# A change to a kernel

A Trainium2 kernel in raw Bass. Each change is traced through the code before it is run; then its result is given, and at the end why.

## The inputs

From the reference program:

~~~python
kernel_name = 'mk_macaron_d1_jaxref_r8_eb19ef'
_drawn_inputs = setup_inputs
def setup_inputs(seed: int=0):
    np.random.seed(seed)
    _w = jnp.asarray
    def _L0_attn_setup():
        import jax, jax.numpy as jnp
        import numpy as np
        B, T, C, H = (4, 256, 128, 16)
        D = C // H
        SCALE = float(np.sqrt(C / H))
        key = jax.random.key(seed)
        ks = jax.random.split(key, 6)
        s = 0.02
        return {'X': jax.random.normal(ks[0], (B, T, C), dtype=jnp.float32), 'Wq': jax.random.normal(ks[1], (C, C), dtype=jnp.float32) * s, 'Wk': jax.random.normal(ks[2], (C, C), dtype=jnp.float32) * s, 'Wv': jax.random.normal(ks[3], (C, C), dtype=jnp.float32) * s, 'Wo': jax.random.normal(ks[4], (C, C), dtype=jnp.float32) * s, 'bo': jax.random.normal(ks[5], (C,), dtype=jnp.float32) * s}
    _L0_attn_in = _L0_attn_setup()
    def _L0_ffn_setup():
        import jax, jax.numpy as jnp
        import numpy as np
        BLOCK = 16
        _GRID = jnp.array([0.0, 0.5, 1.0, 1.5, 2.0, 3.0, 4.0, 6.0], dtype=jnp.float32)
        _MID = jnp.array([0.25, 0.75, 1.25, 1.75, 2.5, 3.5, 5.0], dtype=jnp.float32)
        def fp4_quant_dequant(x):
            shape = x.shape
            xb = x.reshape(shape[:-1] + (shape[-1] // BLOCK, BLOCK))
            scale = jnp.max(jnp.abs(xb), axis=-1, keepdims=True) / 6.0
            scale = jnp.maximum(scale, jnp.float32(1e-12))
            xn = xb / scale
            idx = jnp.searchsorted(_MID, jnp.abs(xn))
            q = _GRID[idx] * jnp.sign(xn) * scale
            return q.reshape(shape)
        def fp4_linear(x, w):
            xq = fp4_quant_dequant(x)
            wq = fp4_quant_dequant(w)
            return jnp.einsum('bsk,nk->bsn', xq, wq)
        key = jax.random.key(seed)
        k1, k2, k3, k4 = jax.random.split(key, 4)
        H, I = (128, 352)
        x = jax.random.normal(k1, (4, 512, H), dtype=jnp.float32)
        w_gate = jax.random.normal(k2, (I, H), dtype=jnp.float32) * 0.02
        w_up = jax.random.normal(k3, (I, H), dtype=jnp.float32) * 0.02
        w_down = jax.random.normal(k4, (H, I), dtype=jnp.float32) * 0.02
        return {'x': x, 'w_gate': w_gate, 'w_up': w_up, 'w_down': w_down}
    _L0_ffn_in = _L0_ffn_setup()
    _d = {'L0_attn_X': _L0_attn_in['X'], 'L0_attn_Wq': _L0_attn_in['Wq'], 'L0_attn_Wk': _L0_attn_in['Wk'], 'L0_attn_Wv': _L0_attn_in['Wv'], 'L0_attn_Wo': _L0_attn_in['Wo'], 'L0_attn_bo': _L0_attn_in['bo'], 'L0_ffn_w_gate': _L0_ffn_in['w_gate'], 'L0_ffn_w_up': _L0_ffn_in['w_up'], 'L0_ffn_w_down': _L0_ffn_in['w_down']}
    _x0 = _d['L0_attn_X']
    _d['L0_attn_X'] = jax.random.normal(jax.random.fold_in(jax.random.key(seed), 1), (16, 256, 128), dtype=_x0.dtype)
    del _x0
    return _d
def setup_inputs(seed=0):
    import zlib
    import numpy as np
    out = dict(_drawn_inputs(seed))
    spreads = {}
    factors = {'L0_attn_Wq': 8.0,
     'L0_attn_Wk': 8.0,
     'L0_attn_Wv': 7.223,
     'L0_attn_Wo': 7.073,
     'L0_ffn_w_gate': 5.66,
     'L0_ffn_w_up': 5.501,
     'L0_ffn_w_down': 5.522}
    for name, (base, spread) in spreads.items():
        noise = np.random.default_rng([zlib.crc32(name.encode()), seed]).standard_normal(out[name].shape)
        drawn = base * np.exp(spread * noise) if base else spread * noise
        out[name] = jnp.asarray(drawn.astype(out[name].dtype))
    for name, factor in factors.items():
        out[name] = (out[name] * factor).astype(out[name].dtype)
    return out
~~~

## The kernel

This version passes the check below. Parts that the changes do not touch are left out, as marked.

~~~python
from contextlib import ExitStack
import numpy as np
import concourse.bass as bass
from concourse import mybir
F32 = mybir.dt.float32
BF16 = mybir.dt.bfloat16
I16 = mybir.dt.int16
ALU = mybir.AluOpType
ACT = mybir.ActivationFunctionType
AX_X = mybir.AxisListType.X
P = 128
T = 256
NT = T // P
H = 16
D = 8
BLOCK = 16
# ... lines 17 to 22 stand in the diff
SROWS = QROWS + NM_PARTS
MASK_RUN = 5
MASK_ROWS = -(-T // MASK_RUN)
MASK_POWER = 25
ROWS = SROWS + MASK_ROWS
VW = 32
SLOT = VW // 2
# ... lines 30 to 46 left out
)) for step in steps.split()}
# ... lines 48 to 54 left out
ALONE = FFN_LAG["hq"] - FFN_LAG["xq"]
LAST_ORDER = "hT0 dn0 hT1 dn1".split()
HALF_STEPS = 9
ATT_LAG = {step: lag for lag, steps in enumerate((
    "lnS lnA lnE",
# ... lines 60 to 74 stand in the diff
OT_TURNS = 2
# ... lines 76 to 81 stand in the diff
NM_BUSY = {0: 8, 1: 5}
FFN_TURN = " ".join(f"f.{step}" for step in FFN_ORDER)
WARM = """
f.hT0 f.xT lnN f.hT1 f.xq f.gu0 xT xTc f.lnV f.gu1 qk c1 third f.hq f.h0 f.h1 lnS lnA split lnE f.xr f.lnS f.dn0 f.hr f.lnN f.dn1 v c2 stack
"""
FIRST_SCORES = """
third f.hT0 f.xT lnN f.hT1 f.xq f.gu0 xT xTc f.gu1 qk c1 f.dn0 f.dn1 f.hq f.h0 f.h1 split f.hr f.xr v c2 stack
# ... lines 89 to 100 stand in the diff
"""
SECOND_GATES = "f.xT f.xq f.gu0 oT0 f.gu1 f.hq n0 f.xr f.h0 f.h1 f.hr f.lnN f.xa"
THIRD_GATES = "f.hs f.xT f.xq f.gu0 oT1 f.gu1 f.hq n1"
THIRD_PRODUCTS = "f.xr f.h0 f.h1 f.hr f.lnN f.xa yT"
FOURTH_GATES = "f.hs f.hT0 f.xT f.hT1 f.xq f.gu0 yTc f.gu1 wo f.dn0 f.hq wa"
FOURTH_PRODUCTS = "f.xr f.h0 sS f.h1 sA sE f.lnN f.xa f.hr f.dn1"
ATT_TO_FFN = [(0, 16, FULL.replace("ST4", "f.lnN f.xa ST4")), (1, 17, FULL.replace("ST4", "f.lnN f.xa ST4")), (None, 18, FULL), (None, 19, FULL),
              (1, 20, LAST_PROBS), (2, 20, LAST_RESIDUAL), (2, 21, LAST_VALUES), (3, 22, SECOND_GATES),
              (4, 22, THIRD_GATES), (None, 21, "sS sA sE"), (4, 22, THIRD_PRODUCTS), (5, 22, FOURTH_GATES), (5, 22, FOURTH_PRODUCTS)]
VECTOR_COPIES = {"oc0": (14, 15), "oc1": (14,), "yTc": (13, 14), "f.xT": (0,)}
WOVEN_THIRDS = 3
BEHIND_EXPS = 12
# ... lines 113 to 123 stand in the diff
SERIES.update({f"AV{g}": ("AV", g, GROUPS) for g in range(GROUPS)})
def count(step, b):
    name, n, length = SERIES[step]
    return name, length * b + n + 1
def bank_user_before(step, it, batches):
    at = ATT_ORDER.index(step)
    users = [s for s in ATT_ORDER if ATT_BANK.get(s) == ATT_BANK[step]]
    earlier = [s for s in users if ATT_ORDER.index(s) < at][::-1]
    later = [s for s in users if ATT_ORDER.index(s) >= at][::-1]
    if not isinstance(it, int):
# ... lines 134 to 143 stand in the diff
    return isinstance(b, int) and (b, c) in TAIL
def scores_taken_before(bank, b, c):
    k = TAIL.index((b, c))
    earlier = [n for n in range(k) if TAIL_BANKS[n] == bank]
    if earlier:
# ... lines 149 to 157 left out
    return isinstance(b, int) and b in VECTOR_COPIES[step]
def wait_apart(eng, semaphore, n, passed):
    eng.wait_ge(semaphore, n)
    if not isinstance(n, int):
        eng.sem_inc(passed, 1)
class Pipeline:
    def __init__(self, order, lag, unroll, batches, steps, end=None):
        self.order, self.lag, self.unroll, self.batches, self.steps = order, lag, unroll, batches, steps
# ... lines 166 to 177 left out
        for it in its:
# ... lines 179 to 183 left out
def all_phases(eng, ffn1, att, ffn2, last, done=0):
# ... lines 185 to 204 left out
        for it in {turn[n] for turn in turns} - {None}:
            for step, lag in pipeline.lag.items():
                assert (pipeline is ffn, it, step) in woven or not 0 <= it - lag < pipeline.batches, (it, step)
def macaron_kernel(nc, X, Wq, Wk, Wv, Wo, bo, Wg, Wu, Wd, out):
    NB, _, C = X.shape
# ... lines 210 to 220 left out
    with ctx:
        def sb(name, shape, dt=F32, home=ctx):
            return home.enter_context(nc.sbuf_tensor(name, shape, dt))
        def sem(name):
            return ctx.enter_context(nc.semaphore(name))
        x_all = sb("x_all", [P, NB, NT, C])
        ident = sb("ident", [P, P])
        ident_bf = sb("ident_bf", [P, P], BF16)
# ... lines 229 to 251 left out
        class NormBuffers:
            def __init__(self, n, turns, kept=1):
# ... lines 254 to 263 left out
                self.shift_ready = sem(f"{n}_shift_ready")
                self.out_ready = sem(f"{n}_out_ready")
# ... lines 266 to 282 left out
        aln = NormBuffers("aln", 1)
        gln = NormBuffers("gln", 0, NB)
        a_xT = sb("a_xT", [P, XT_TURNS, T])
        qk_rest = sb("qk_rest", [P, 2 * T])
        qk_parts = sb("qk_parts", [P, PART_TURNS, PARTS, 2 * T], BF16)
# ... lines 288 to 300 stand in the diff
        q_dram = nc.dram_tensor("q_parts", (ATT_UNROLL, PARTS, D, H, T), BF16, kind="Internal").ap()
        k_dram = nc.dram_tensor("k_parts", (ATT_UNROLL, 2 * PARTS - 1, D, H, T), BF16, kind="Internal").ap()
        banks = [ctx.enter_context(nc.psum_tensor(f"bank{i}", [P, 512], F32)) for i in range(8)]
        s0, s1, s2, st0, st1, ot0, at0, at1 = banks
        att_ps = {"s0": s0, "s1": s1, "s2": s2, "st0": st0, "st1": st1, "ot0": ot0, "at0": at0, "at1": at1}
# ... lines 306 to 315 left out
        x_loaded = [sem(f"x_loaded{i}") for i in range(len(X_CHUNKS))]
        w_cleared, w_loaded, wd_loaded, wa_loaded, bias_loaded = (
            sem("w_cleared"), sem("w_loaded"), sem("wd_loaded"), sem("wa_loaded"), sem("bias_loaded"))
        v_cleared = sem("v_cleared")
        wqk_ready, consts, ones_ready, ones_stacked = sem("wqk_ready"), sem("consts"), sem("ones_ready"), sem("ones_stacked")
        mask_q_ready, mask_k_ready, masks_stacked = sem("mask_q_ready"), sem("mask_k_ready"), sem("masks_stacked")
        wT_filled, wT_read = sem("wT_filled"), sem("wT_read")
        h_half_ready, x_amax_ready = sem("h_half_ready"), sem("x_amax_ready")
        f_sum_ready, f_squares_ready, f_var_ready = sem("f_sum_ready"), sem("f_squares_ready"), sem("f_var_ready")
        f_xT_filled, f_xT_read = sem("f_xT_filled"), sem("f_xT_read")
        gu_filled = [sem(f"gu{j}_filled") for j in range(NT)]
        silu_ready = [sem(f"gu{j}_silu_ready") for j in range(NT)]
        h_ready = [sem(f"gu{j}_h_ready") for j in range(NT)]
        hT_filled = [sem(f"hT{j}_filled") for j in range(NT)]
        hT_read = [sem(f"hT{j}_read") for j in range(NT)]
        dn_filled, x_ready = sem("dn_filled"), sem("x_ready")
        series = sorted({name for name, _, _ in SERIES.values()})
        filled = {k: sem(f"{k}_filled") for k in series}
        taken = {k: sem(f"{k}_taken") for k in series}
# ... lines 335 to 341 stand in the diff
        last_dn = (st1, ot0)
        def halved(base, b):
            return base and isinstance(b, int) and b == LAST
        def alone(b):
            return isinstance(b, int) and b + ALONE >= NB
        passed_act = sem("passed_act")
        passed_sp, passed_pool, passed_dve, passed_pe = sem("passed_sp"), sem("passed_pool"), sem("passed_dve"), sem("passed_pe")
        CONSTS = 8
        block = ctx.enter_context(nc.Block())
        @block.sync
        def _(sp):
            def load_x(n):
                lo, hi = X_CHUNKS[n]
                sp.dma_start(x_all[:, lo:hi], x_dram[:, lo:hi]).then_inc(x_loaded[n], 16)
            load_x(0)
            raw = w_raw[:, :].rearrange("p (t c) -> p t c", c=P)
            for n, w in ((0, Wg), (KT, Wu)):
                sp.dma_start(raw[:, n:n + KT - 1, :], w[0:(KT - 1) * P, :].rearrange("(t p) c -> p t c", p=P)).then_inc(w_loaded, 16)
                sp.dma_start(raw[0:KLAST, n + KT - 1, :], w[(KT - 1) * P:I, :]).then_inc(w_loaded, 16)
            load_x(1)
            sp.dma_start(w_raw[:, wn_gu:wn_gu + I], Wd).then_inc(wd_loaded, 16)
            load_x(2)
            for n, w in enumerate((Wq, Wk, Wv, Wo)):
                sp.dma_start(wqkvo[:, n, :], w).then_inc(wa_loaded, 16)
# ... lines 366 to 371 left out
            sp.wait_ge(ones_ready, 1)
            sp.dma_start(k_stack[QROWS:SROWS, :, :, :].rearrange("p s h t -> p (s h) t"),
                         ones[:, :].unsqueeze(1).to_broadcast([NM_PARTS, ATT_UNROLL * H, T])).then_inc(ones_stacked, 16)
            for stack, rows, ready, steps in ((q_stack, mask_q, mask_q_ready, MASK_RUN + 1), (k_stack, mask_k, mask_k_ready, MASK_RUN + 2)):
                sp.wait_ge(ready, steps)
                sp.dma_start(stack[SROWS:ROWS, :, :, :].rearrange("p s h t -> p (s h) t"),
                             rows[:, :].unsqueeze(1).to_broadcast([MASK_ROWS, ATT_UNROLL * H, T])).then_inc(masks_stacked, 16)
            def stack(b, s, it):
                wait_apart(sp, parts3_ready, b + 1, passed_sp)
                if not first(b, 1):
                    wait_apart(sp, stacks_loaded, 16 * N_LOADED * b, passed_sp)
# ... lines 383 to 385 left out
                wait_apart(sp, parts_stored, 16 * N_STORED * (b + 1), passed_sp)
                if not first(b, ATT_UNROLL):
                    wait_apart(sp, filled["ST"], CHUNKS * (b - ATT_UNROLL + 1), passed_sp)
                part = D * H * T
                for stack, parts, apart in ((q_stack, q_dram[s], 0), (k_stack, k_dram[s], part)):
                    turns = bass.AP(parts.tensor, parts.offset, [[H * T, PARTS * D], [apart, PARTS], [1, H * T]])
                    sp.dma_start(stack[0:QROWS, s], turns).then_inc(stacks_loaded, 16)
                width = HG * P
# ... lines 394 to 405 stand in the diff
            with sp.Fori(0, LAST, 1) as b:
                wait_apart(sp, x_ready, b + NB + 1, passed_sp)
                sp.dma_start(out_dram[:, b, :, :], x_all[:, b, :, :]).then_inc(stored, 16)
            for j in range(NT):
                sp.wait_ge(last_x, j + 1)
                sp.dma_start(out_dram[:, LAST, j, :], x_all[:, LAST, j, :]).then_inc(stored, 16)
            sp.wait_ge(stored, 16 * (LAST + NT))
        @block.gpsimd
        def _(pool):
# ... lines 415 to 418 left out
            nc.gpsimd.memset(ident_bf[:, :], 0.0).then_inc(consts, 1)
# ... lines 420 to 425 left out
            def inverse_std(ln, n):
                pool.wait_ge(ln.step, LNSTEPS * (n + 1))
                nc.gpsimd.tensor_tensor(ln.mean_neg[:, :], ln.mv[:, :, 0], minus_one[:, :], ALU.mult).then_inc(ln.mean_neg_ready, 1)
                at = n
                if ln.kept == 1:
                    at = 0
# ... lines 432 to 500 left out
            def bias(b, s, it):
                pool.wait_ge(aln.out_ready, NT * (b + 1))
                nc.gpsimd.tensor_tensor(x_all[:, b, :, :], x_all[:, b, :, :], bias2[:, :, :], ALU.add).then_inc(bias_added, 1)
            def mask(c):
                r = c % 3
                heads, stride = (2, T) if r < 2 else (HG, P)
                def f(b, s, it):
                    wait_apart(pool, taken["ST"], CHUNKS * b + c + 1, passed_pool)
                    v = probs[:, c, :].rearrange("p (h q) -> p h q", q=stride)[:, :, 0:P]
                    nc.gpsimd.affine_select(out=v, in_=v, compare_op=ALU.is_ge, fill=0.0, base=0,
                                            pattern=[[0, heads], [1, P]], channel_multiplier=-1).then_inc(masked, 1)
# ... lines 512 to 540 left out
        def _(act):
            def norm_apply(ln, by, turn, n, b, out_used):
# ... lines 543 to 545 left out
                at = 0 if by.kept == 1 else b
# ... lines 547 to 591 left out
                    def f(b, s, it):
                        act.wait_ge(gu_filled[j], b + base + 1)
                        if base or not first(b, 1):
                            act.wait_ge(h_ready[j], b + base)
                        nc.scalar.activation(f_silu[:, j, :], ps.gate[j][:, 0:I], ACT.Silu).then_inc(silu_ready[j], 1)
                    return f
                def h_copy(j):
                    def f(b, s, it):
                        act.wait_ge(hT_filled[j], b + base + 1)
                        if base or not first(b, 1):
                            act.wait_ge(dn_filled, b + base)
                        cols = slice(P * j, P * j + P)
                        nc.scalar.copy(f_hT[:, 0:KT - 1, cols],
                                       ps.hT[:, 0:(KT - 1) * P].rearrange("p (t c) -> p t c", c=P)).then_inc(hT_read[j], 1)
                        nc.scalar.copy(f_hT[0:KLAST, KT - 1, cols], ps.hT[0:KLAST, (KT - 1) * P:KT * P]).then_inc(hT_read[j], 1)
# ... lines 607 to 614 left out
            def wait_filled(step, b):
                k, n = count(step, b)
                act.wait_ge(filled[k], n)
                return att_ps[ATT_BANK[step]], taken[k]
            def a_norm(b, s, it):
                norm_apply(aln, aln, 0, b, b, (filled["xT"], b) if not first(b, 1) else None)
            def a_x_copy(b, s, it):
                ps, done = wait_filled("xT", b)
                if not first(b, XT_TURNS):
                    act.wait_ge(filled["v"], b - XT_TURNS + 1)
                nc.scalar.copy(a_xT[:, s % XT_TURNS, :], ps[:, 0:T]).then_inc(done, 1)
            def first_parts(b, s, it):
                ps, _ = wait_filled("qk", b)
                if not first(b, PART_TURNS):
                    act.wait_ge(parts_stored, 16 * N_STORED * (b - PART_TURNS + 1))
                nc.scalar.copy(qk_parts[:, s % PART_TURNS, 0, :], ps[:, :]).then_inc(parts1_ready, 1)
            def second_parts(b, s, it):
                act.wait_ge(taken["qk"], b + 1)
                nc.scalar.copy(qk_parts[:, s % PART_TURNS, 1, :], qk_rest[:, :]).then_inc(parts2_ready, 1)
            def v_copy(b, s, it):
                ps, done = wait_filled("v", b)
                if first(b, 1):
                    act.wait_ge(consts, CONSTS)
                if not first(b, ATT_UNROLL):
# ... lines 639 to 649 stand in the diff
                    ps, done = wait_filled(f"ST{c}", b)
                    if in_tail(c, b):
                        ps = att_ps[TAIL_BANKS[TAIL.index((b, c))]]
                    if not first(b, 1):
                        act.wait_ge(filled["AV"], GROUPS * (b - 1) + g + 1)
                    nc.scalar.activation(probs[:, c, :], ps[:, :], ACT.Exp, scale=SCALE).then_inc(done, 1)
                return f
            def o_copy(pair):
                def f(b, s, it):
                    if copied_by_vector(f"oc{pair}", b):
                        return
                    act.wait_ge(filled["AV"], GROUPS * b + 2 * pair + 2)
                    if not first(b, OT_TURNS):
                        act.wait_ge(filled["oT"], NT * (b - OT_TURNS + 1))
                    nc.scalar.copy(oT[:, s % OT_TURNS, pair, :], att_ps[AV_BANK][:, 0:T]).then_inc(taken["AV"], 1)
                return f
            def y_copy(b, s, it):
                if copied_by_vector("yTc", b):
                    return
                ps, done = wait_filled("yT", b)
                if not first(b, 1):
                    act.wait_ge(filled["wo"], b)
                nc.scalar.copy(yT[:, :], ps[:, 0:T]).then_inc(done, 1)
# ... lines 673 to 675 left out
            ffn1.peeled([0, 1, 2])
            act.wait_ge(wT_filled, 1)
            for n in range(2):
                nc.scalar.copy(wguT[:, n, :], banks[n][:, 0:I]).then_inc(wT_read, 1)
            ffn1.peeled([3, 4])
# ... lines 681 to 687 stand in the diff
                def f():
                    act.wait_ge(last_filled, j + 1)
                    nc.scalar.copy(x_all[:, LAST, j, :], last_dn[j][:, 0:C]).then_inc(last_x, 1)
                return f
            last = {f"hT{j}": lambda j=j: ffn2.steps[f"hT{j}"](LAST, LAST % FFN_UNROLL, ffn2.stop - 1) for j in range(NT)}
# ... lines 693 to 695 left out
        def _(dve):
# ... lines 697 to 699 left out
            def quantise(*jobs, x_with_amax=None):
# ... lines 701 to 704 left out
                for q, s, n, src, released, ready in jobs:
                    if q is not x_with_amax:
                        for source in ready:
                            dve.wait_ge(*source)
                        nc.vector.tensor_reduce(q.amax[:, :], blocks(q, src), AX_X, ALU.max, apply_absolute_value=True).then_inc(q.step, 1)
# ... lines 710 to 726 left out
                for q, s, n, src, released, ready in jobs:
                    wait(q, n, 4)
                    upper = q.normed[:, :].bitcast(I16).rearrange("p (n two) -> p n two", two=2)[:, :, 1]
# ... lines 730 to 754 left out
            def norm_variance(ln, n):
                dve.wait_ge(ln.step, LNSTEPS * n + 2 * NT)
                nc.vector.tensor_scalar(ln.var_eps[:, :], ln.mv[:, :, 1], EPS, None, ALU.add).then_inc(ln.step, 1)
# ... lines 758 to 771 left out
            def quantise_half(j, s):
# ... lines 773 to 789 left out
                upper = q.normed[:, cols].bitcast(I16).rearrange("p (n two) -> p n two", two=2)[:, :, 1]
# ... lines 791 to 840 left out
                    def f(b, s, it):
                        n = b + base
                        dve.wait_ge(silu_ready[j], n + 1)
                        if base or not first(b, 1):
                            dve.wait_ge(hquant.step, QSTEPS * (n - 1) + NORMED)
                        nc.vector.tensor_tensor(f_h[:, j, :], f_silu[:, j, :], ps.up[j][:, 0:I], ALU.mult).then_inc(h_ready[j], 1)
# ... lines 847 to 863 left out
            def wait_filled(step, b):
                k, n = count(step, b)
                dve.wait_ge(filled[k], n)
                return att_ps[ATT_BANK[step]], taken[k]
# ... lines 868 to 870 left out
            def rest(b, s, it):
                dve.wait_ge(parts1_ready, b + 1)
                if not first(b, 1):
                    dve.wait_ge(parts3_ready, b)
                nc.vector.tensor_tensor(qk_rest[:, :], att_ps[ATT_BANK["qk"]][:, :], qk_parts[:, s % PART_TURNS, 0, :],
                                        ALU.subtract).then_inc(taken["qk"], 1)
            def row_max(c):
# ... lines 878 to 892 stand in the diff
                    v = ps[:, 0:H * SLOT].rearrange("p (h w) -> p h w", w=SLOT)
                    if not first(b, 1):
                        dve.wait_ge(filled["yT"], b)
                    nc.vector.reciprocal(row_inv[:, j, :], v[:, :, D]).then_inc(inv_ready, 1)
                    dve.wait_ge(inv_ready, NT * b + j + 1)
                    nc.vector.tensor_tensor(y[:, j, :].rearrange("p (h d) -> p h d", d=D), v[:, :, 0:D],
                                            row_inv[:, j, :].unsqueeze(2).to_broadcast([P, H, D]), ALU.mult).then_inc(done, 1)
                return f
            def wo_add(b, s, it):
                ps, done = wait_filled("wo", b)
# ... lines 903 to 905 left out
            def o_copy(pair):
                def f(b, s, it):
                    if copied_by_vector(f"oc{pair}", b):
                        dve.wait_ge(filled["AV"], GROUPS * b + 2 * pair + 2)
                        dve.wait_ge(filled["oT"], NT * (b - OT_TURNS + 1))
                        nc.vector.tensor_copy(oT[:, s % OT_TURNS, pair, :], att_ps[AV_BANK][:, 0:T]).then_inc(taken["AV"], 1)
                return f
            def y_copy(b, s, it):
                if copied_by_vector("yTc", b):
                    ps, done = wait_filled("yT", b)
                    dve.wait_ge(filled["wo"], b)
                    nc.vector.tensor_copy(yT[:, :], ps[:, 0:T]).then_inc(done, 1)
            def out_stats(b, s, it):
                wait_apart(dve, taken["wo"], b + 1, passed_dve)
                norm_stats(gln, b, b)
# ... lines 921 to 927 stand in the diff
            all_phases(dve, ffn1, Pipeline(ATT_ORDER, ATT_LAG, ATT_UNROLL, NB, steps), ffn2, {})
        @block.tensor
        def _(pe):
            def keep_busy(bank, times):
                for _ in range(times):
                    nc.tensor.matmul(bank[:, :], zeros_bf[:, 0, :], zeros_bf[:, :, :].rearrange("p h k -> p (h k)"), start=True, stop=True)
# ... lines 934 to 949 left out
                    last = nc.tensor.transpose(banks[7][0:rows, C * t:C * t + C], wd[:, t, 0:rows], ident[:, :])
                last.then_inc(wT_filled, 1)
            def ffn(base, ps):
                def x_transpose(b, s, it):
# ... lines 954 to 960 stand in the diff
                    if isinstance(b, int):
                        keep_busy(ps.xT, X_BUSY[n // NB].get(b, 0))
                    pe.wait_ge(xquant.ready, n + 1)
                    for j in range(NT):
                        last = nc.tensor.transpose(ps.xT[:, P * j:P * j + P], xquant.out[:, s, C * j:C * j + C], ident[:, :])
                    last.then_inc(f_xT_filled, 1)
                def gate_up(j):
                    def f(b, s, it):
                        n = b + base
                        if base and first(b, 1):
                            for bank in (("s0", "s1"), ("s2",))[j]:
                                pe.wait_ge(taken["ST"], last_scores_in(bank))
                        pe.wait_ge(f_xT_read, n + 1)
                        if base or not first(b, 1):
                            pe.wait_ge(h_ready[j], n)
                        x = f_xT[:, s, P * j:P * j + P]
                        nc.tensor.matmul(ps.gate[j][:, 0:I], x, wguT[:, 0, :], start=True, stop=True)
                        nc.tensor.matmul(ps.up[j][:, 0:I], x, wguT[:, 1, :], start=True, stop=True).then_inc(gu_filled[j], 1)
                    return f
                def h_transpose(j):
                    def f(b, s, it):
                        n = b + base
                        if base and first(b, 1):
                            pe.wait_ge(taken["ST"], CHUNKS * NB)
                        if halved(base, b):
                            pe.wait_ge(last_ready, j + 1)
                        elif base and j == 0:
                            pe.wait_ge(h_half_ready, b + 1)
                        else:
                            pe.wait_ge(hquant.ready, n + 1)
                        if j:
                            pe.wait_ge(hT_read[0], 2 * (n + 1))
                        elif base or not first(b, 1):
                            pe.wait_ge(hT_read[1], 2 * n)
                        for t in range(KT):
                            k = P if t < KT - 1 else KLAST
                            last = nc.tensor.transpose(ps.hT[0:k, P * t:P * t + P],
                                                       hquant.out[:, s, I * j + P * t:I * j + P * t + k], ident[:, :])
                        last.then_inc(hT_filled[j], 1)
# ... lines 1000 to 1007 left out
                    def f():
                        pe.wait_ge(x_ready, 2 * NB - 1)
                        down_half(last_dn[j][:, 0:C], LAST, 2 * NB - 1, j).then_inc(last_filled, 1)
                    return f
                def down(j):
                    def f(b, s, it):
                        n = b + base
                        if j == 0:
                            if not base and first(b, 1):
                                pe.wait_ge(wT_read, 4)
                            if base or not first(b, 1):
                                pe.wait_ge(x_ready, n)
                            if base and first(b, 1):
                                pe.wait_ge(taken["ST"], CHUNKS * NB)
                        last = down_half(ps.dn[:, C * j:C * j + C], b, n, j)
                        if j == NT - 1:
                            last.then_inc(dn_filled, 1)
# ... lines 1025 to 1031 left out
            def bank_for(step, b, it):
                user = bank_user_before(step, it, NB)
                if user:
                    k, n = count(*user)
                    pe.wait_ge(taken[k], n)
                elif ATT_BANK[step] == "st1":
                    pe.wait_ge(f_xT_read, NB)
                elif ATT_BANK[step] in ("s0", "s1", "s2", "st0"):
                    for ready in h_ready:
                        pe.wait_ge(ready, NB)
                elif ATT_BANK[step] == "at0":
                    pe.wait_ge(x_ready, NB)
                return att_ps[ATT_BANK[step]], filled[SERIES[step][0]]
            def a_x_transpose(b, s, it):
                ps, done = bank_for("xT", b, it)
                pe.wait_ge(aln.out_ready, NT * (b + 1))
# ... lines 1048 to 1050 left out
            def qk(b, s, it):
# ... lines 1052 to 1054 left out
                pe.wait_ge(taken["xT"], b + 1)
                for n in range(2):
                    last = nc.tensor.matmul(ps[:, T * n:T * n + T], wqk[:, n].rearrange("c d h -> c (d h)"), a_xT[:, s % XT_TURNS, :], start=True, stop=True)
                last.then_inc(done, 1)
            def v(b, s, it):
                ps, done = bank_for("v", b, it)
                pe.wait_ge(taken["xT"], b + 1)
                for j in range(NT):
# ... lines 1063 to 1069 stand in the diff
                    if c == 0 and first(b, 1):
                        pe.wait_ge(ones_stacked, 16)
                        pe.wait_ge(masks_stacked, 16 * 2)
                    if c == 0:
                        pe.wait_ge(stacks_loaded, 16 * N_LOADED * (b + 1))
                    for h in range(n):
                        last = nc.tensor.matmul(ps[:, keys * h:keys * h + keys], q_stack[0:ROWS, s, h0 + h, P * j:P * j + P],
# ... lines 1077 to 1091 stand in the diff
                    if in_tail(c, b):
                        bank = TAIL_BANKS[TAIL.index((b, c))]
                        name, n = scores_taken_before(bank, b, c)
                        pe.wait_ge(taken[name], n)
# ... lines 1096 to 1103 stand in the diff
                        last = nc.tensor.matmul(ps[:, w * n:w * n + w], k_stack[0:SROWS, s, HG * g + h, k0:k0 + P],
                                                q_stack[0:SROWS, s, HG * g + h, q0:T], start=True, stop=True)
                    last.then_inc(done, 1)
                return f
            def attend(g):
                pair, half = g // 2, g % 2
                def window(s, j, i):
                    head = 2 * HG * pair + 2 * i + half
                    at = VW * head + (0 if half else SLOT)
                    return v_stack[:, s, j, at:at + VW]
                def f(b, s, it):
                    ps = att_ps[AV_BANK]
                    if half == 0:
                        if g == 0 and first(b, 1):
                            pe.wait_ge(x_ready, NB)
                        else:
                            pe.wait_ge(taken["AV"], PAIRS * b + pair)
                    if g == 0:
                        pe.wait_ge(taken["v"], b + 1)
                    pe.wait_ge(masked, CHUNKS * b + 3 * g + 3)
# ... lines 1124 to 1132 left out
                    last.then_inc(filled["AV"], 1)
                return f
            def o_transpose(j):
                def f(b, s, it):
                    ps, done = bank_for(f"oT{j}", b, it)
                    pe.wait_ge(taken["AV"], PAIRS * (b + 1))
                    for g in range(PAIRS):
                        last = nc.tensor.transpose(ps[:, P * g:P * g + P], oT[:, s % OT_TURNS, g, P * j:P * j + P], ident[:, :])
                    last.then_inc(done, 1)
                return f
            def y_transpose(b, s, it):
                ps, done = bank_for("yT", b, it)
                pe.wait_ge(taken["oT"], NT * (b + 1))
                for j in range(NT):
                    last = nc.tensor.transpose(ps[:, P * j:P * j + P], y[:, j, :], ident[:, :])
                last.then_inc(done, 1)
            def wo(b, s, it):
                ps, done = bank_for("wo", b, it)
                pe.wait_ge(taken["yT"], b + 1)
# ... lines 1152 to 1158 stand in the diff
            steps.update({f"oT{j}": o_transpose(j) for j in range(NT)})
            (ffn1, _), (ffn2, last) = ffn(0, ffn1_ps), ffn(NB, ffn2_ps)
            ffn1.peeled(range(5))
            transpose_down()
            all_phases(pe, ffn1, Pipeline(ATT_ORDER, ATT_LAG, ATT_UNROLL, NB, steps), ffn2, last, 5)
# ... lines 1164 to 1181 left out
~~~

## The check

Each version is built for the chip and then run in the instruction-level simulator with its race detector on. The run must end, and the outputs must be finite and agree with the reference within bounds. A version can fail by a data race, a semaphore race, a deadlock, NaN or inf, wrong values, a read of memory that it has not written, or a refusal by the build. The simulator fills memory that was never written with NaN and refuses most reads of bytes that still belong to an earlier tile.

## Change 1, to the kernel above

~~~diff
--- before.py
+++ after.py
@@ -17,6 +17,9 @@
 HG = 4
 GROUPS = H // HG
 CHUNKS = 3 * GROUPS
+HALVES = 2
+HH = H // HALVES
+S_BLOCKS = [block for g in range(GROUPS) for block in ((0, HG * g, HG), (1, HG * g, 2), (1, HG * g + 2, 2))]
 PARTS = 3
 QROWS = PARTS * PARTS * D
 NM_PARTS = 2
@@ -60,15 +63,15 @@
     "lnN bias xT xTc qk c1 split c2",
     "third stack v",
     "",
-    "S0 S1 S2 S3 S4 S5 S6 S7 S8 S9 S10 S11",
-    "nmS nm ST0 ST1 ST2 ST3 ST4",
+    "S0 S1 S2 S3 S4 S5 S6 S7 S8 S9 S10 S11 ns0 nm0",
+    "ns1 nm1 ST0 ST1 ST2 ST3 ST4",
     "ST5 ST6 ST7 ST8 ST9 ST10 ST11 AV0 AV1 AV2 AV3 oc0 oc1",
     "oT0 oT1 n0 n1 yT yTc wo wa sS sA sE",
 )) for step in steps.split()}
 ATT_ORDER = """
-nmS ST5 S0 oT0 third  ST6 n0 S1  ST7 nm lnN S2 stack  ST8 S3 oT1 n1 AV0 AV1 bias
-ST9 oc0 xT S4  ST10 xTc lnS S5 yT  yTc ST11 lnA S6  ST0 lnE S7 wo qk c1
-ST1 wa S8  ST2 split S9 AV2 AV3  ST3 c2 oc1 sS S10 v  ST4 sA S11 sE
+ns1 ST5 S0 oT0 third  ST6 n0 S1  ST7 nm1 lnN S2 stack  ST8 S3 oT1 n1 AV0 AV1 bias
+ST9 oc0 xT S4  ST10 xTc lnS S5 yT  yTc ns0 ST11 lnA S6  ST0 lnE S7 wo qk c1
+ST1 wa S8  ST2 split S9 nm0 AV2 AV3  ST3 c2 oc1 sS S10 v  ST4 sA S11 sE
 """.split()
 ATT_UNROLL = 4
 PART_TURNS = 2
@@ -76,6 +79,7 @@
 XT_TURNS = 2
 NM_TURNS = ATT_UNROLL - 1
 NM_BUFFERS = 2
+FIRST_SCORES_AT = 4
 FFN1_END = 13
 WEIGHTS_BUSY = 13
 X_BUSY = ({2: 10, 11: 6, 12: 6, 13: 3, 14: 3, 15: 3}, {1: 14, 2: 8, 3: 6})
@@ -89,12 +93,12 @@
 """
 FIRST_REST = "f.hT0 f.hT1 f.dn0 f.dn1 f.hq f.hr"
 REST_TRANSPOSES = "f.hT0 f.hT1 f.dn0 f.dn1"
-REST_SCORES = "S0 S1 S2 lnS S3 f.hT0 S4 lnA S5 f.hT1 S6 lnE S7 f.dn0 S8 f.dn1 S9 S10 S11"
+REST_SCORES = "S0 S1 S2 lnS S3 f.hT0 S4 lnA S5 f.hT1 S6 lnE S7 f.dn0 S8 ns0 f.dn1 S9 S10 nm0 S11"
 FULL = " ".join(ATT_ORDER)
 FFN_TO_ATT = [(13, None, FFN_TURN), (14, 0, WARM), (15, 1, WARM), (16, 2, WARM), (17, 3, WARM), (18, 4, FIRST_SCORES),
               (19, None, FIRST_REST), (20, None, REST_TRANSPOSES), (21, 4, REST_SCORES), (None, 1, "bias"), (None, 2, "bias"),
               (None, 3, "bias"), (None, 4, "bias"), (None, 5, FULL), (None, 6, FULL), (None, 7, FULL)]
-LAST_PROBS = "nmS ST5 oT0 n0  ST6 nm f.xq  ST7 oT1  ST8  ST9 n1  ST10  ST11 AV0 yT f.xr"
+LAST_PROBS = "ns1 ST5 oT0 n0  ST6 nm1 f.xq  ST7 oT1  ST8  ST9 n1  ST10  ST11 AV0 yT f.xr"
 LAST_RESIDUAL = "f.lnN f.xa  ST0  ST1 AV1 oc0 yTc  ST2 AV2  ST3  ST4 AV3 wo f.xq oc1 wa sS sA sE"
 LAST_VALUES = """
 ST5  ST6 f.xT  ST7 oT0 n0  ST8  ST9 AV0  ST10  ST11 f.xr f.gu0 AV1 f.gu1 oT1 n1 oc0 yT yTc AV2 AV3 f.h0 wo f.h1 wa oc1
@@ -113,11 +117,12 @@
 TAIL = [(14, c) for c in range(5, CHUNKS)] + [(15, c) for c in range(CHUNKS)]
 TAIL_BANKS = "st1 st0 s0 s1 s2 st1 st0 s0 s1 s2 st1 st0 s2 st1 st0 s2 st1 st0 st1".split()
 assert sorted(FFN_ORDER) == sorted(FFN_LAG) and sorted(FFN2_ORDER) == sorted(FFN2_LAG) and sorted(ATT_ORDER) == sorted(ATT_LAG)
-ATT_BANK = {"oT0": "at0", "oT1": "at0", "yT": "at0", "wo": "at0", "nm": "at1", "xT": "at1", "qk": "at1", "v": "at1"}
+ATT_BANK = {"oT0": "at0", "oT1": "at0", "yT": "at0", "wo": "at0", "nm0": "at1", "nm1": "at1", "xT": "at1", "qk": "at1", "v": "at1"}
 ATT_BANK.update({f"S{c}": f"s{c % 3}" for c in range(CHUNKS)})
 ATT_BANK.update({f"ST{c}": f"st{c % 2}" for c in range(CHUNKS)})
 AV_BANK = "ot0"
-SERIES = {k: (k, 0, 1) for k in ("xT", "qk", "v", "nm", "yT", "wo")}
+SERIES = {k: (k, 0, 1) for k in ("xT", "qk", "v", "yT", "wo")}
+SERIES.update({f"nm{n}": ("nm", n, HALVES) for n in range(HALVES)})
 SERIES.update({f"oT{j}": ("oT", j, NT) for j in range(NT)})
 SERIES.update({f"S{c}": ("S", c, CHUNKS) for c in range(CHUNKS)})
 SERIES.update({f"ST{c}": ("ST", c, CHUNKS) for c in range(CHUNKS)})
@@ -134,10 +139,12 @@
         s, back = (earlier[0], 0) if earlier else (later[0], 1)
         return s, it - back - ATT_LAG[s]
     for back in range(it + 1):
-        for s in (earlier if back == 0 else users[::-1]):
-            if 0 <= it - back - ATT_LAG[s] < batches:
+        for s in sorted(users, key=lambda s: -place(s, it - back)):
+            if (back or place(s, it) < place(step, it)) and 0 <= it - back - ATT_LAG[s] < batches:
                 return s, it - back - ATT_LAG[s]
     return None
+def place(step, it):
+    return len(ATT_ORDER) if step == "nm0" and it == FIRST_SCORES_AT else ATT_ORDER.index(step)
 def first(b, n):
     return isinstance(b, int) and b < n
 def in_tail(c, b):
@@ -288,13 +295,13 @@
         q_stack = sb("q_stack", [P, ATT_UNROLL, H, T], BF16)
         k_stack = sb("k_stack", [P, ATT_UNROLL, H, T], BF16)
         v_stack = sb("v_stack", [P, ATT_UNROLL, NT, H * VW])
-        nm = sb("nm", [P, NM_BUFFERS, NT, NM_PARTS * H])
-        nmT = sb("nmT", [NM_PARTS * H, ATT_UNROLL, T], BF16)
+        nm = sb("nm", [P, NM_BUFFERS, HALVES, NT, NM_PARTS * HH])
+        nmT = sb("nmT", [NM_PARTS * HH, HALVES, ATT_UNROLL, T], BF16)
         row_inv = sb("row_inv", [P, NT, H])
         y = sb("y", [P, NT, C])
         yT = sb("yT", [P, T])
-        def nm_upper(s, j):
-            return nm[:, s % NM_BUFFERS, j].bitcast(BF16).rearrange("p (w two) -> p w two", two=2)[:, :, 1]
+        def nm_upper(s, half):
+            return nm[:, s % NM_BUFFERS, half].bitcast(BF16).rearrange("p j (w two) -> p j w two", two=2)[:, :, :, 1]
         def v_slots(s, n):
             return v_stack[:, s:s + n].rearrange("p s j (h w) -> p (s j) h w", w=VW)[:, :, :, SLOT:VW]
         v_stack_words = v_stack[:, :, :, :].rearrange("p s j w -> p (s j w)").bitcast(BF16).rearrange("p (n w) -> p n w", w=HG * P)
@@ -335,7 +342,8 @@
         parts1_ready, parts2_ready, parts3_ready = (
             sem("parts1_ready"), sem("parts2_ready"), sem("parts3_ready"))
         parts_stored, stacks_loaded, bias_added = sem("parts_stored"), sem("stacks_loaded"), sem("bias_added")
-        nm_step, nm_loaded, masked, inv_ready = sem("nm_step"), sem("nm_loaded"), sem("masked"), sem("inv_ready")
+        nm_step, masked, inv_ready = sem("nm_step"), sem("masked"), sem("inv_ready")
+        nm_loaded = [sem(f"nm{n}_loaded") for n in range(HALVES)]
         stored = sem("stored")
         last_step, last_ready, last_filled, last_x = sem("last_step"), sem("last_ready"), sem("last_filled"), sem("last_x")
         LAST = NB - 1
@@ -394,12 +402,17 @@
                 sp.dma_start(q_stack[QROWS:SROWS, s].rearrange("p h t -> p (h t)").rearrange("p (n w) -> p n w", w=width),
                              zeros_bf[0:NM_PARTS].rearrange("p h k -> p (h k)").unsqueeze(1)
                              .to_broadcast([NM_PARTS, H * T // width, width])).then_inc(stacks_loaded, 16)
-            def load_nm(b, s, it):
-                wait_apart(sp, taken["nm"], b + 1, passed_sp)
-                if not first(b, NM_TURNS):
-                    wait_apart(sp, filled["ST"], CHUNKS * (b - NM_TURNS + 1), passed_sp)
-                sp.dma_start(q_stack[QROWS:SROWS, s, :, :], nmT[:, s, :]).then_inc(nm_loaded, 16)
-            att = Pipeline(ATT_ORDER, ATT_LAG, ATT_UNROLL, NB, {"stack": stack, "nm": load_nm})
+            def load_nm(half):
+                heads = slice(HH * half, HH * half + HH)
+                def f(b, s, it):
+                    wait_apart(sp, taken["nm"], HALVES * b + half + 1, passed_sp)
+                    if not first(b, 1):
+                        wait_apart(sp, nm_loaded[half], 16 * b, passed_sp)
+                    sp.dma_start(q_stack[QROWS:SROWS, s, heads, :], nmT[:, half, s, :]).then_inc(nm_loaded[half], 16)
+                return f
+            sp_steps = {"stack": stack}
+            sp_steps.update({f"nm{n}": load_nm(n) for n in range(HALVES)})
+            att = Pipeline(ATT_ORDER, ATT_LAG, ATT_UNROLL, NB, sp_steps)
             att.peeled(range(att.start))
             att.loop(sp)
             att.peeled(range(att.end, att.stop))
@@ -639,11 +652,13 @@
                     act.wait_ge(filled["AV"], GROUPS * (b - ATT_UNROLL + 1))
                 nc.scalar.copy(v_slots(s, 1)[:, :, :, 0:D],
                                ps[:, 0:T].rearrange("p (j h d) -> p j h d", j=NT, d=D)).then_inc(done, 1)
-            def nm_copy(b, s, it):
-                ps, done = wait_filled("nm", b)
-                if not first(b, NM_TURNS):
-                    act.wait_ge(nm_loaded, 16 * (b - NM_TURNS + 1))
-                nc.scalar.copy(nmT[:, s, :], ps[0:NM_PARTS * H, 0:P].bitcast(BF16)).then_inc(done, 1)
+            def nm_copy(half):
+                def f(b, s, it):
+                    ps, done = wait_filled(f"nm{half}", b)
+                    if not first(b, NM_TURNS):
+                        act.wait_ge(nm_loaded[half], 16 * (b - NM_TURNS + 1))
+                    nc.scalar.copy(nmT[:, half, s, :], ps[0:NM_PARTS * HH, 0:P].bitcast(BF16)).then_inc(done, 1)
+                return f
             def exp(c):
                 g = c // 3
                 def f(b, s, it):
@@ -681,7 +696,8 @@
             act.wait_ge(wT_filled, 2)
             nc.scalar.mul(wdT[:, 0:KT - 1, :], banks[7][:, 0:(KT - 1) * C].rearrange("p (t c) -> p t c", c=C), 0.5).then_inc(wT_read, 1)
             nc.scalar.mul(wdT[0:KLAST, KT - 1, :], banks[7][0:KLAST, (KT - 1) * C:KT * C], 0.5).then_inc(wT_read, 1)
-            steps = {"lnN": a_norm, "xTc": a_x_copy, "c1": first_parts, "c2": second_parts, "v": v_copy, "nm": nm_copy, "yTc": y_copy}
+            steps = {"lnN": a_norm, "xTc": a_x_copy, "c1": first_parts, "c2": second_parts, "v": v_copy, "yTc": y_copy}
+            steps.update({f"nm{n}": nm_copy(n) for n in range(HALVES)})
             steps.update({f"ST{c}": exp(c) for c in range(CHUNKS)})
             steps.update({f"oc{pair}": o_copy(pair) for pair in range(PAIRS)})
             def last_copy(j):
@@ -878,15 +894,18 @@
                 def f(b, s, it):
                     ps, done = wait_filled(f"S{c}", b)
                     if c == 0 and not first(b, NM_BUFFERS):
-                        dve.wait_ge(filled["nm"], b - NM_BUFFERS + 1)
-                    j, h0, n = (0, 4 * c, 4) if c < 4 else (1, 2 * (c - 4), 2)
-                    nc.vector.tensor_reduce(nm[:, s % NM_BUFFERS, j, h0:h0 + n], ps[:, :].rearrange("p (h k) -> p h k", h=n), AX_X,
+                        dve.wait_ge(filled["nm"], HALVES * (b - NM_BUFFERS + 1))
+                    j, h0, n = S_BLOCKS[c]
+                    half, at = h0 // HH, h0 % HH
+                    nc.vector.tensor_reduce(nm[:, s % NM_BUFFERS, half, j, at:at + n], ps[:, :].rearrange("p (h k) -> p h k", h=n), AX_X,
                                             ALU.max, negate=True).then_inc(done, 1)
                 return f
-            def split_max(b, s, it):
-                dve.wait_ge(taken["S"], CHUNKS * (b + 1))
-                upper = nm[:, s % NM_BUFFERS].bitcast(BF16).rearrange("p j (w two) -> p j w two", two=2)[:, :, :, 1]
-                nc.vector.tensor_tensor(upper[:, :, H:], nm[:, s % NM_BUFFERS, :, 0:H], upper[:, :, 0:H], ALU.subtract).then_inc(nm_step, 1)
+            def split_max(half):
+                def f(b, s, it):
+                    dve.wait_ge(taken["S"], CHUNKS * b + CHUNKS // HALVES * (half + 1))
+                    upper = nm_upper(s, half)
+                    nc.vector.tensor_tensor(upper[:, :, HH:], nm[:, s % NM_BUFFERS, half, :, 0:HH], upper[:, :, 0:HH], ALU.subtract).then_inc(nm_step, 1)
+                return f
             def normalise(j):
                 def f(b, s, it):
                     ps, done = wait_filled(f"oT{j}", b)
@@ -921,7 +940,7 @@
             ffn1, ffn2 = ffn(0, ffn1_ps), ffn(NB, ffn2_ps)
             steps = {"sS": out_stats, "sA": lambda b, s, it: norm_aggregate(gln, b),
                      "sE": lambda b, s, it: norm_variance(gln, b), "lnS": a_stats, "lnA": lambda b, s, it: norm_aggregate(aln, b),
-                     "lnE": lambda b, s, it: norm_variance(aln, b), "split": rest, "nmS": split_max, "wa": wo_add, "yTc": y_copy}
+                     "lnE": lambda b, s, it: norm_variance(aln, b), "split": rest, "ns0": split_max(0), "ns1": split_max(1), "wa": wo_add, "yTc": y_copy}
             steps.update({f"S{c}": row_max(c) for c in range(CHUNKS)})
             steps.update({f"n{j}": normalise(j) for j in range(NT)})
             steps.update({f"oc{pair}": o_copy(pair) for pair in range(PAIRS)})
@@ -954,7 +973,7 @@
                     n = b + base
                     if base:
                         if first(b, 1):
-                            pe.wait_ge(taken["nm"], NB)
+                            pe.wait_ge(taken["nm"], HALVES * NB)
                         pe.wait_ge(silu_ready[1], n)
                     if base or not first(b, 1):
                         pe.wait_ge(f_xT_read, n)
@@ -1063,7 +1082,7 @@
                     last = nc.tensor.matmul(ps[:, C * j:C * j + C], a_xT[:, s % XT_TURNS, P * j:P * j + P], wqkvo[:, 2, :], start=True, stop=True)
                 last.then_inc(done, 1)
             def scores(c):
-                j, h0, n = (0, 4 * c, 4) if c < 4 else (1, 2 * (c - 4), 2)
+                j, h0, n = S_BLOCKS[c]
                 keys = P * (j + 1)
                 def f(b, s, it):
                     ps, done = bank_for(f"S{c}", b, it)
@@ -1077,15 +1096,17 @@
                                                 k_stack[0:ROWS, s, h0 + h, 0:keys], start=True, stop=True)
                     last.then_inc(done, 1)
                 return f
-            def nm_transpose(b, s, it):
-                ps, done = bank_for("nm", b, it)
-                if isinstance(b, int):
-                    keep_busy(ps, NM_BUSY.get(b, 0))
-                wait_apart(pe, nm_step, b + 1, passed_pe)
-                o = ps[0:NM_PARTS * H, 0:P].bitcast(BF16)
-                for j in range(NT):
-                    last = nc.tensor.transpose(o[:, P * j:P * j + P], nm_upper(s, j), ident_bf[:, :])
-                last.then_inc(done, 1)
+            def nm_transpose(half):
+                def f(b, s, it):
+                    ps, done = bank_for(f"nm{half}", b, it)
+                    if half and isinstance(b, int):
+                        keep_busy(ps, NM_BUSY.get(b, 0))
+                    wait_apart(pe, nm_step, HALVES * b + half + 1, passed_pe)
+                    o = ps[0:NM_PARTS * HH, 0:P].bitcast(BF16)
+                    for j in range(NT):
+                        last = nc.tensor.transpose(o[:, P * j:P * j + P], nm_upper(s, half)[:, j], ident_bf[:, :])
+                    last.then_inc(done, 1)
+                return f
             def scores_T(c):
                 g, r = c // 3, c % 3
                 def f(b, s, it):
@@ -1096,8 +1117,8 @@
                         ps, done = att_ps[bank], filled["ST"]
                     else:
                         ps, done = bank_for(f"ST{c}", b, it)
-                    if c == 0:
-                        pe.wait_ge(nm_loaded, 16 * (b + 1))
+                    if c % (CHUNKS // HALVES) == 0:
+                        pe.wait_ge(nm_loaded[c // (CHUNKS // HALVES)], 16 * (b + 1))
                     heads, k0, q0 = (range(2 * r, 2 * r + 2), 0, 0) if r < 2 else (range(HG), P, P)
                     w = T - q0
                     for n, h in enumerate(heads):
@@ -1152,7 +1173,8 @@
                 for j in range(NT):
                     last = nc.tensor.matmul(ps[:, C * j:C * j + C], yT[:, P * j:P * j + P], wqkvo[:, 3, :], start=True, stop=True)
                 last.then_inc(done, 1)
-            steps = {"xT": a_x_transpose, "qk": qk, "v": v, "nm": nm_transpose, "yT": y_transpose, "wo": wo}
+            steps = {"xT": a_x_transpose, "qk": qk, "v": v, "yT": y_transpose, "wo": wo}
+            steps.update({f"nm{n}": nm_transpose(n) for n in range(HALVES)})
             steps.update({f"S{c}": scores(c) for c in range(CHUNKS)})
             steps.update({f"ST{c}": scores_T(c) for c in range(CHUNKS)})
             steps.update({f"AV{g}": attend(g) for g in range(GROUPS)})
~~~

### Trace

1. Hunks in order.
- Constants: `HALVES`, `HH = 8`, `S_BLOCKS` (chunk to row tile and heads).
- `ATT_LAG`, `ATT_ORDER`, `REST_SCORES`, `LAST_PROBS`: `nmS`/`nm` become `ns0 nm0` (lag 4) and `ns1 nm1` (lag 5); `FIRST_SCORES_AT = 4`.
- `ATT_BANK`, `SERIES`: both halves use bank at1, series "nm" of length 2.
- `bank_user_before`, `place`: integer iterations sort by place.
- Buffers: `nm` [P,2,2,2,16], `nmT` [16,2,4,256], new `nm_upper`.
- Semaphores: `nm_loaded` becomes a list of two.
- SP `load_nm(half)`: the wait on `filled["ST"]` is replaced by one on `nm_loaded[half]`.
- ScalarE `nm_copy(half)`; VectorE `row_max`, `split_max(half)`; TensorE `scores`, `nm_transpose(half)`, `scores_T`; FFN2's bank wait becomes `HALVES * NB`.

2. Chunk map. For g = 0, `S_BLOCKS` gives (0,0,4), (1,0,2), (1,2,2); for g = 3, (0,12,4), (1,12,2), (1,14,2). Chunks 0 to 5 cover heads 0 to 7 in both row tiles, and 6 to 11 cover heads 8 to 15. Width is 4 x 128 or 2 x 256, both 512 fp32, one bank. `half, at = h0 // HH, h0 % HH`: chunk 9 gives half 1, at 4, so `nm[..., 1, 0, 4:8]`. Every word 0 to 7 of each half and tile is written. Both `scores` and `row_max` use the same table, which closes agreement.

3. Split. `dve.wait_ge(taken["S"], CHUNKS * b + CHUNKS // HALVES * (half + 1))` needs 6 or 12 for batch 0. These increments come from VectorE itself, in chunk order. `ns0` stands after S5 in `ATT_ORDER` and after S8 in `REST_SCORES`; `ns1` stands first in the next iteration, after all of S0 to S11. So no wait is for a later instruction of the same queue. The output `upper[:, :, HH:]` is [P,2,8] in words 8 to 15; the inputs are [P,2,8] as well. All upper halves of the 16 words are then written, and `nm_upper` reads only those. The Trainium skill's PSUM page restricts PSUM operands only; these are in SBUF.

4. Reuse of `nm`. `dve.wait_ge(filled["nm"], HALVES * (b - NM_BUFFERS + 1))`: at b = 2 it waits for 2, both transposes of batch 0; at b = 15 for 28, batch 13 complete. S0 of b is at iteration b+4 and nm1 of b-2 at b+3, so it is met in order. Closed.

5. `nm_step` order is ns0(0)=1, ns1(0)=2, ns0(1)=3. In iteration b+5, ns1(b) comes first and ns0(b+1) later. TensorE waits for `HALVES * b + half + 1`: 1, 2, 3, agreeing. The series count `2b + n + 1` for `filled` and `taken` follows the same order in TensorE and ScalarE. Closed.

6. Bank at1 in the loop: order is nm1, xT, qk, nm0, v. With a symbolic `it`: nm1 waits for v of it-3, the previous iteration; xT for nm1 of it-5; qk for xT; nm0 for qk; v for nm0 of it-4. The value for v is 2(it-4)+1. Each waits for the immediately preceding user.

7. Bank at1 when peeled. Could iteration 4 go wrong, where nm0 runs after v? `place("nm0", 4)` is the length of the order. So v(2) finds qk; nm0(0) finds v(2), `taken["v"]` 3; at iteration 5, nm1(0) looks back one iteration and sorts nm0 first, waiting for `taken["nm"]` 1. Then xT(4) finds nm1(0). At iteration 19, v would be batch 17, out of range, so nm1(14) finds nm0(14) of iteration 18, value 29. At 20, nm1(15) finds nm0(15), value 31. Other banks have no nm0, so the sort reproduces the old reversed order. Closed.

8. Transpose and copy. `o = ps[0:16, 0:P].bitcast(BF16)` is [16,256]; each j writes 128 columns from [P,16] bf16 with `ident_bf`. Output columns have unit step and even runs, the case the Trainium skill's PSUM page says lands right for 2-byte transposes. `nm_copy` reads PSUM and writes SBUF `nmT[:, half, s, :]`, legal for ScalarE. `keep_busy` is now behind `if half`, after `bank_for`, so it overwrites only a released bank.

9. `nmT` reuse: slot 4 batches back; ScalarE waits for `16 * (b - 2)`, the load of b-3 landed. Closed.

10. The load. The destination is [2, 8, 256] at rows 72:74, the source 16 rows of 256; row = part*8 + head, matching the destination order. Does dropping the `filled["ST"]` wait let a load overwrite rows that ST of b-4 reads? `stack(b)`, earlier on SP, waits `filled["ST"], CHUNKS * (b - ATT_UNROLL + 1)`, all ST of b-4, before it writes the slot. Closed by that line.

11. Does the load hit the zeros that S(b) still reads? `taken["nm"]` 2b+1 follows nm_step 2b+1, which follows `taken["S"]` 12b+6, so S0 to S5, the only readers of heads 0 to 7, have completed. S6 to S11 read other heads, disjoint free bytes. The zero DMA landed before S0 through `stacks_loaded`. Half 1 waits for 12b+12. Closed.

12. Two DMAs on one semaphore: the DMA page warns of mixed partial counts. `wait_apart(sp, nm_loaded[half], 16 * b, passed_sp)` lets the next load go only after the former's full count, and each half has its own semaphore. TensorE waits `16 * (b + 1)` at c = 0 and c = 6, so heads 0-7 and 8-15 respectively. No mixing.

13. Deadlock. SP per iteration: nm1(it-5), stack(it-2), nm0(it-4). Stack may wait for ST11(it-6) later in the same iteration. Before it, TensorE needs ST6 to ST11(it-6), whose nm1 load was issued the iteration before. ST0(it-5) needs nm0(it-5), also from the iteration before. At the end, ST0(15) in iteration 20 needs nm0(15) from 19, and ST6(15) in 21 needs nm1(15), from 20. TensorE nm0 waits on ns0, which follows S5 and n1; n1 needs oT1, earlier on TensorE. No cycle.

14. The sorted assertion holds. Woven coverage: ns0/nm0 are in `REST_SCORES` for iteration 4 and in `FULL` for 5 to 7 and 16 to 19; ns1/nm1 are also in `LAST_PROBS` for 20. FFN2 waits for 32 = all nm copies. `nm` stays at 512 bytes and `nmT` grows from 2048 to 4096 bytes; the full SBUF total cannot be formed from the printed lines.

15. Weighing: no fault was found. The riskiest new access is the half-0 write into `q_stack` while S6 to S11 still read the slot and without the old ST wait; it closes by disjoint heads, the `12b+6` count and the ST wait in `stack`. What remains is the unprinted space total. The forecast is a pass.

Verdict before the run: it passes the check (chance of passing: 88 in 100).

### Result

The version passed the check. It also gave the right result on a Trainium2 chip.

## Why change 1 passed

A near version deadlocked:

~~~text
DeadlockException: Deadlock detected!
simulate(): machine quiescent with 14 timeline(s) still parked — deadlock:
  Core 0: PE waits for ACT, ACT waits for PE.
  The program has branches, so an instruction said to be still to come may never run.
  Core 0: PE is stuck at I-6033 (EventSemaphore, just before kernel.py:1079): nm_taken (Sem177) is 0 and must be >= 1. ACT I-2110 (TensorCopy, kernel.py:657) would add 1, but comes 23 instructions after I-2076, where ACT is stuck; 23 more instructions would add to it.
  Core 0: ACT is stuck at I-2076 (TensorCopy, kernel.py:6
~~~

From that version to this one:

~~~diff
--- before.py
+++ after.py
@@ -80,4 +80,5 @@
 NM_TURNS = ATT_UNROLL - 1
 NM_BUFFERS = 2
+FIRST_SCORES_AT = 4
 FFN1_END = 13
 WEIGHTS_BUSY = 13
@@ -139,8 +140,10 @@
         return s, it - back - ATT_LAG[s]
     for back in range(it + 1):
-        for s in (earlier if back == 0 else users[::-1]):
-            if 0 <= it - back - ATT_LAG[s] < batches:
+        for s in sorted(users, key=lambda s: -place(s, it - back)):
+            if (back or place(s, it) < place(step, it)) and 0 <= it - back - ATT_LAG[s] < batches:
                 return s, it - back - ATT_LAG[s]
     return None
+def place(step, it):
+    return len(ATT_ORDER) if step == "nm0" and it == FIRST_SCORES_AT else ATT_ORDER.index(step)
 def first(b, n):
     return isinstance(b, int) and b < n
~~~

The fragile place is bank `at1` in iteration 4, the first scores. `FFN_TO_ATT` runs that iteration as `(18, 4, FIRST_SCORES)`, which contains `v` of batch 2, and only later as `(21, 4, REST_SCORES)`, which contains `nm0` of batch 0. `ATT_ORDER` has them the other way round: `nm0` before `v`.

The near version looked up the bank's previous user by `ATT_ORDER`. So `v` of batch 2 found `nm0` of batch 0, in range since 4 - 4 = 0, and waited for `taken["nm"]` to reach 1. That transpose stands later on the same TensorE queue. The message shows it: `nm_taken (Sem177) is 0 and must be >= 1`, and the ACT copy that would raise it comes 23 instructions after the one where ACT is stuck. The near version is three lines shorter up to there, so its line 1079 is the matmul in `v` and its line 657 the copy in `nm_copy`. The stuck ACT copy is likely `v_copy`; the message is cut before its full line number.

The line that keeps it right is `return len(ATT_ORDER) if step == "nm0" and it == FIRST_SCORES_AT else ATT_ORDER.index(step)`. Then `v` of batch 2 finds `qk` of batch 3, `nm0` of batch 0 finds `v` of batch 2, and `nm1` in iteration 5 finds `nm0`. The rule, from the code and the message: a wait must name a user already issued earlier on that queue.

The trace in hindsight. The forecast was right. Step 7 decided it: it asked whether iteration 4 goes wrong, followed `place` and found `v` of batch 2 behind `qk`, with `nm0` of batch 0 waiting for `taken["v"]` 3 and `nm1` of batch 0 for `taken["nm"]` 1. Those counts recompute, as do 29 and 31 at iterations 19 and 20. No conclusion is false, but step 7 names the wrong `v` for iteration 19: `nm1` stands before `v` and looks back to iteration 18, where `v` would be batch 16, not 17; that is out of range as well, so 29 stands.

Step 15 named the `q_stack` load as the riskiest access; the near run shows the `at1` order broke more easily, which step 7 had closed. Step 14 left the space total open; the pass settles that the build fits. The correct result on the chip is a fact of its own, not drawn from the simulator.

To carry over. When a change adds a step to a shared PSUM bank and computes each wait from a nominal order, check every peeled or woven iteration whose real issue order differs, because a wait for a user issued later on the same queue deadlocks.
